# A change to a kernel

A Trainium2 kernel in raw Bass. Each change is traced through the code before it is run; then its result is given, and at the end why.

## The inputs

From the reference program:

~~~python
kernel_name = 'mk_flamingo_gated_d1_seqx_r4_57fc34'
~~~

The reference program's inputs, by name, type and shape:

~~~text
x: float32 [4, 512, 256]
ctx_2048: float32 [4, 512, 512]
mask_BxS2_ik0: int32 [4, 512]
g_xattn: float32 [1]
g_ffn: float32 [1]
L0_xattn_b: float32 [1]
L0_ffn_w_gate: int32 [768, 256]
L0_ffn_w_up: int32 [768, 256]
L0_ffn_w_down: int32 [256, 768]
~~~

## The kernel

This version passes the check below. Parts that the changes do not touch are left out, as marked.

~~~python
from contextlib import ExitStack
import concourse.bass as bass
from concourse import mybir
F32 = mybir.dt.float32
F16 = mybir.dt.float16
BF16 = mybir.dt.bfloat16
I32 = mybir.dt.int32
ALU = mybir.AluOpType
ACT = mybir.ActivationFunctionType
AX = mybir.AxisListType
P = 128
NH, DH = 8, 32
HG = P // DH
NG = NH // HG
NPART = 3
# ... lines 16 to 22 left out
SQUARES = 512
# ... lines 24 to 27 left out
WIDE = "wide_"
FILL_FROM = 1
ON_ACT = ((1, 1), (2, 0), (2, 1), (3, 0), (3, 1))
class Plan:
    def __init__(self, steps, n_early, early_banks, banks, emptied_by):
        self.emptied_by = emptied_by
        self.nth, self.of_kind, self.fill, self.who, self.rank = {}, {}, {}, [], []
        self.banks, self.before, last = [], [], {}
        for place, step in enumerate(steps):
# ... lines 37 to 41 left out
            if engine is not None:
                n = self.fill[step] = len(self.who)
                choice = early_banks if place < n_early else banks
                bank = choice[n % len(choice)]
# ... lines 46 to 50 left out
    def bank(self, step):
        return self.banks[self.fill[step]]
    def filled(self, step):
        return self.fill[step] + 1
    def emptied(self, step):
        n = self.fill[step]
        return self.emptied_by[self.who[n]], self.rank[n]
# ... lines 58 to 61 left out
        mine = [n for n, b in enumerate(self.banks) if b == bank]
# ... lines 63 to 65 left out
    if kind in ("mask_t", "k_stack", "flag_sum", "row_max", "attn_t", "k_block", "fill_t"):
        return "act" if kind == "k_stack" and step[1:] in ON_ACT else "dve"
    if kind in ("mask_rows", "max_t", "q_wide", "n_t"):
# ... lines 69 to 75 left out
def stats_of(which, r):
    first = r - r % 2
    return first if which == 1 and r in STATS_PAIRS.get((1, first), ()) else r
def halves_of(step):
    kind, which, r = step
# ... lines 81 to 83 left out
CODES = {"br": "bias_row", "mc": "mask_cast", "mt": "mask_t", "eb": "exp_bias", "fr": "fill_row", "ft": "fill_t",
         "wu": "warm_up", "wc": "w_cast", "wn": "w_turn", "sq": "squares", "ck": "check", "fs": "flag_sum",
         "ys": "y_scale", "sa": "stats1", "sb": "stats2", "na": "norm1", "nb": "norm2", "ha": "high1", "hb": "high2",
         "la": "low1", "lb": "low2", "du": "dup", "kp": "k_parts", "kr": "k_rest", "ks": "k_stack", "qs": "q_stack",
         "qn": "q_turn", "rm": "row_max", "mx": "max_t", "sc": "scores", "wo": "weigh_o", "wd": "weigh_d",
         "oc": "o_copy", "at": "attn_t", "nt": "n_t", "nn": "n_turn", "hi": "hidden", "pr": "product",
         "hs": "h_split", "do": "down", "fi": "finish", "jp": "jump"}
ORDER = {
    "sp": """
# ... lines 93 to 136 stand in the diff
    r, dot, i = (code[2:] or "0").partition(".")
    r, i = int(r), int(i or 0)
    b, half = divmod(r, 2)
    if name[-1] in "12" and name[:-1] in ("stats", "high", "low"):
        return name[:-1], int(name[-1]), r
    if name in ("q_stack", "attn_t"):
        return name, b, 2 * half + i
# ... lines 144 to 162 left out
def wide_steps(B, MT, NC):
    R = 2 * B
# ... lines 165 to 171 left out
        for half in range(2):
# ... lines 173 to 184 left out
def flamingo_block_kernel(nc, x, ctx, mask, g_xattn, g_ffn, attn_b, w_gate, w_up, w_down, out):
    B, S, D = x.shape
    SK = ctx.shape[1]
    HID = w_gate.shape[0]
    QT, NC, MT, KD = S // P, SK // P, HID // P, D // P
    LAST = NC - 1
    NT, R, SH = B * QT, 2 * B, S // 2
# ... lines 192 to 194 left out
    with stack:
        def sb(name, shape, dt):
            return stack.enter_context(nc.sbuf_tensor(name, shape, dt))
        def sem(name):
            return stack.enter_context(nc.semaphore(name))
        x_sb = sb("x_sb", [P, NT, D], F32)
        kv = sb("kv", [P, B, 2 * D], F32)
        kv_rest = sb("kv_rest", [P, LAST, 2 * D], F32)
        NLB = 4
        norm32 = sb("norm32", [P, NLB, 2, D], F32)
        norm16 = sb("norm16", [P, 2, 2, 2, D], F16)
        q_parts = sb("q_parts", [P, NLB, 2 * NH, 2, 2, DH], F16)
        k_parts = sb("k_parts", [P, 2, NH, 2, 2, DH], F16)
        q_stacks = sb("q_stacks", [P, B, QT, NH, P], F16)
# ... lines 209 to 215 stand in the diff
        w_d_t = sb("w_d_t", [P, KD, MT, P], F16)
        n_t16 = sb("n_t16", [P, 2, 2, 2 * KD, P], F16)
        NHB = 4
        tanh_h = sb("tanh_h", [P, 2, SH], F32)
# ... lines 220 to 231 stand in the diff
        neg_half = sb("neg_half", [P, 4], F32)
        gates = sb("gates", [P, 3], F32)
        tanh_g = sb("tanh_g", [P, 2], F32)
        y_scale = sb("y_scale", [P, 1], F32)
# ... lines 236 to 249 left out
        dump = kv_rest[:, 1:LAST, :].rearrange("p c d -> p (c d)").rearrange("p (b d) -> p b d", b=B)
        NZERO = B * NC + NSUMS
        checks = sb("checks", [P, NZERO + B], F32)
        verdict = sb("verdict", [1, 4], F32)
        wide_flag = sb("wide_flag", [1, 1], I32)
        max_c = sb("max_c", [P, QT, NH, NC], F32)
        neg_max = sb("neg_max", [P, QT, NH], F32)
# ... lines 257 to 263 stand in the diff
        neg_count = sb("neg_count", [1, NF], F32)
        share = sb("share", [1, NF], F32)
        fill_row = sb("fill_row", [P, NF, P], F16)
# ... lines 267 to 269 left out
        max_cols16 = sb("max_cols16", [P, QT, P], F16)
# ... lines 271 to 285 left out
        WORK, SCORES, O_BANK, HID_BANKS, Y_BANK = (0, 1), (2, 3), 4, (5, 6), 7
        def bank32(n):
            return ps[:, n, :]
# ... lines 289 to 294 left out
        def sums_at(wide):
            return bank32(HID_BANKS[0])[:, 0:SH] if wide else bank32(O_BANK)[:, SH:2 * SH]
        x_loaded = [sem(f"x_loaded{r}") for r in range(R)]
        kv_loaded = [sem(f"kv_loaded{b}") for b in range(B)]
        kv_rest_loaded = sem("kv_rest_loaded")
        mask_row_loaded, bias_row_ready = sem("mask_row_loaded"), sem("bias_row_ready")
        fill_row_ready = sem("fill_row_ready")
# ... lines 302 to 308 stand in the diff
        dve_done = sem("dve_done")
        mask_cast, bias_split = sem("mask_cast"), sem("bias_split")
        key_bias_ready, exp_bias_ready = sem("key_bias_ready"), sem("exp_bias_ready")
        checks_made, squares_summed = sem("checks_made"), sem("squares_summed")
        flag_ready = sem("flag_ready")
        k_high, k_low = sem("k_high"), sem("k_low")
        var_ready, rstd_ready = sem("var_ready"), sem("rstd_ready")
        normed1, normed2 = sem("normed1"), sem("normed2")
        norm_high, norm_low, q_doubled = sem("norm_high"), sem("norm_low"), sem("q_doubled")
        w_cast, w_wide_cast = sem("w_cast"), sem("w_wide_cast")
        work_filled = sem("work_filled")
# ... lines 320 to 330 stand in the diff
        stored = sem("stored")
        last_finished, last_stored = sem("last_finished"), sem("last_stored")
        narrow, steps, n_early = narrow_orders(NC)
        wide = wide_steps(B, MT, NC)
        plan = Plan(steps + wide, n_early, WORK + HID_BANKS, WORK, emptied_by)
# ... lines 336 to 338 left out
        def ln_slot(kind, which, r):
            pre = WIDE if kind.startswith(WIDE) else ""
            return norm_place[f"{pre}norm{which}", r] % NLB
        def norm_before(kind, which, r):
            pre = WIDE if kind.startswith(WIDE) else ""
# ... lines 344 to 352 left out
        def wait_norm_used(eng, kind, which, r):
            before = norm_before(kind, which, r)
# ... lines 355 to 361 left out
            elif w == 1:
                if (WIDE + "q_wide", p // 2, NG - 1) in plan.nth:
                    eng.wait_ge(work_filled, plan.filled((WIDE + "q_wide", p // 2, NG - 1)))
            else:
                eng.wait_ge(work_filled, plan.filled((WIDE + "n_t", p)))
# ... lines 367 to 381 left out
        def q_stack_out(step):
            _, b, qt = step
            return (q_stacks[:, b, qt, :, :],
                    bank16(plan.bank(step)).rearrange("p (h k) -> p h k", h=NH))
        def k_half_out(step):
            _, b, g = step
            return (k_stacks[:, b, g * HG:(g + 1) * HG, :],
                    bank32(plan.bank(step)).rearrange("p (h k) -> p h k", h=HG))
        def wide_weights_out(step):
            wh, part = divmod(step[1], 2)
            w, half = divmod(wh, 2)
            M2 = MT // 2
            got = bank32(plan.bank(step))[:, 0:M2 * P].rearrange("p (m k) -> p m k", m=M2)
# ... lines 395 to 406 left out
        def _(sp):
# ... lines 408 to 429 left out
            def run(steps):
                for step in steps:
# ... lines 432 to 456 left out
                    elif kind == "load":
# ... lines 458 to 460 left out
                        if b >= 1:
                            used = plan.nth[WIDE + "weigh_d", b - 1, 1, NG - 1, NC - 1]
                            sp.wait_ge(weighed, used + 1)
# ... lines 464 to 481 left out
            store_rows(R - 1, last_stored)
            sp.wait_ge(last_stored, 16)
            sp.wait_ge(stored, 16 * (R - 1))
# ... lines 485 to 505 stand in the diff
                for step in steps:
                    kind = step[0].removeprefix(WIDE)
                    if kind == "stats":
# ... lines 509 to 525 left out
                    elif kind == "norm2":
                        r = step[1]
                        slot = ln_slot(step[0], 2, r)
                        pre = step[0].replace("norm2", "stats")
                        pool.wait_ge(rstd_ready, plan.nth[pre, 2, r] + 1)
                        wait_norm_used(pool, step[0], 2, r)
                        for i in range(2):
                            ins = pool.tensor_scalar(norm32[:, slot, i, :], x_sb[:, 2 * r + i, :],
                                                     neg_mean[:, small(2, r), i:i + 1], rstd[:, small(2, r), i:i + 1],
                                                     ALU.add, ALU.mult)
# ... lines 536 to 538 left out
                        full, high, low = norm_parts(step)
                        pool.tensor_tensor(low, full, high, ALU.subtract).then_inc(norm_low, 1)
                    elif kind == "k_parts" and step[1]:
                        b = step[1]
# ... lines 543 to 554 stand in the diff
                        pool.wait_ge(h_high, n + 1)
                        pool.tensor_tensor(h16[:, r % 2, m, 1, :], h32[:, n % NHB, :], h16[:, r % 2, m, 0, :],
                                           ALU.subtract).then_inc(h_low, 1)
            mine = narrow["pool"]
# ... lines 559 to 567 left out
        def _(act):
            act.dma_start(mask_row[:, :, :], mask[:, LAST * P:SK].unsqueeze(0)).then_inc(mask_row_loaded, 16)
            act.dma_start(mask_raw[:, :], mask.rearrange("b (c k) -> (b c) k", k=P)).then_inc(mask_loaded, 16)
            act.wait_ge(pool_done, CONSTS)
            act.activation(max_sel16[:, :, :], head_rows[:, :].unsqueeze(2).to_broadcast((P, NH, P)), ACT.Copy
                           ).then_inc(selector_ready, 1)
            def run(steps):
                for step in steps:
                    kind, is_wide = step[0].removeprefix(WIDE), step[0].startswith(WIDE)
                    if kind == "high":
                        _, which, r = step
                        wait_normed(act, ("stats", which, r))
                        old = r - (NLB if which == 1 else 2)
                        if old >= 0:
                            if which == 2 and old in N_BY_DMA:
                                act.wait_ge(n_turned[old], 16)
                            elif which == 1 and old >= Q_BY_DMA:
                                act.wait_ge(q_turned[2 * old], 16)
                                act.wait_ge(q_turned[2 * old + 1], 16)
                            else:
                                act.wait_ge(work_filled, plan.filled(
                                    ("q_stack", old // 2, 2 * (old % 2) + 1) if which == 1 else ("n_t", old)))
                        full, high, _ = norm_parts(step)
                        act.activation(high, full, ACT.Copy).then_inc(norm_high, 1)
# ... lines 592 to 617 left out
                    elif kind == "squares":
# ... lines 619 to 621 left out
                        if i < NSUMS - 1:
                            w, part = divmod(i, MT * D // SQUARES)
# ... lines 624 to 633 left out
                    elif kind == "q_wide":
                        act.wait_ge(work_filled, plan.filled(step))
                        act.activation(q_wide[:, step[2], :], bank32(plan.bank(step)),
                                       ACT.Copy).then_inc(emptied_by["act"], 1)
                    elif kind == "max_t":
                        n = plan.nth[step]
                        act.wait_ge(work_filled, plan.filled(step))
                        if is_wide:
                            act.activation(max_rows[:, n % 2, :], bankb(plan.bank(step))[:, 0:SH],
                                           ACT.Copy).then_inc(emptied_by["act"], 1)
                        else:
                            act.activation(max_rows16[:, n % 2, :], bank16(plan.bank(step))[:, 0:SH],
                                           ACT.Copy).then_inc(emptied_by["act"], 1)
                    elif kind == "scores":
                        b, c, j = step[1], step[4], plan.nth[step]
                        act.wait_ge(scores_filled, j + 1)
                        act.wait_ge(key_bias_ready if is_wide else exp_bias_ready, 1)
                        if j >= NPB:
                            act.wait_ge(weighed, (j - NPB) // 2 + 1)
                        n = b * NC + c
# ... lines 654 to 683 stand in the diff
                        if r >= 2:
                            act.wait_ge(hid_filled, plan.nth[step[0].replace("n_t", "hidden"), r - 2, MT - 1] + 1)
                        if is_wide:
                            act.activation(n_t32[:, r % 2, :, :].rearrange("p k (t s) -> p k t s", t=2),
                                            bank32(plan.bank(step)).rearrange("p (k t s) -> p k t s", k=KD, t=2),
                                           ACT.Copy).then_inc(emptied_by["act"], 1)
                        else:
                            act.activation(n_t16[:, r % 2, :, :, :].rearrange("p t k s -> p k t s"),
                                            bank16(plan.bank(step)).rearrange("p (k t s) -> p k t s", k=2 * KD, t=2),
                                           ACT.Copy).then_inc(emptied_by["act"], 1)
# ... lines 694 to 700 left out
                    elif kind == "h_split":
                        _, r, m = step
# ... lines 703 to 706 left out
                        act.activation(h16[:, r % 2, m, 0, :], h32[:, n % NHB, :], ACT.Copy).then_inc(h_high, 1)
# ... lines 708 to 717 left out
        def _(dve):
            count = [0]
            def mine(ins):
                ins.then_inc(dve_done, 1)
                count[0] += 1
            def wait_mine():
                dve.wait_ge(dve_done, count[0])
# ... lines 725 to 763 left out
            def run(steps):
                for step in steps:
                    kind, is_wide = step[0].removeprefix(WIDE), step[0].startswith(WIDE)
                    if kind == "stats":
                        _, which, r = step
                        halves = halves_of(step)
                        if which == 1:
                            for h in halves:
# ... lines 772 to 778 stand in the diff
                        wait_mine()
                        for h in halves:
                            for i in range(2):
# ... lines 782 to 784 left out
                        if which == 2 or norm1_on_pool((step[0].replace("stats", "norm1"), r)):
                            mine(dve.tensor_scalar(neg_mean[:, at, :], mv[:, at, :, 0], -1.0, None, ALU.mult))
# ... lines 787 to 789 left out
                    elif kind == "norm1" and not norm1_on_pool(step):
                        r = step[1]
                        slot = ln_slot(step[0], 1, r)
                        dve.wait_ge(rstd_ready, plan.nth[step[0].replace("norm1", "stats"), 1, r] + 1)
# ... lines 794 to 796 left out
                        for i in range(2):
                            ins = dve.tensor_scalar(norm32[:, slot, i, :], x_sb[:, 2 * r + i, :],
                                                    mv[:, small(1, r), i, 0:1], rstd[:, small(1, r), i:i + 1],
                                                    ALU.subtract, ALU.mult)
                        ins.then_inc(normed1, 1)
                    elif kind == "dup":
                        r = step[1]
                        dve.wait_ge(norm_low, plan.nth["low", 1, r] + 1)
                        src, dst = (q_parts[:, r % NLB, :, a, :, :].rearrange("p h l d -> p h (l d)")
# ... lines 806 to 817 stand in the diff
                        mine(dve.reciprocal(share[:, :], neg_count[:, :]))
                        wait_mine()
                        dve.scalar_tensor_tensor(out=fill_row[0:1, :, :], in0=mask_row[:, FILL_FROM:B, :], scalar=1.0,
                                                 in1=share[:, :].unsqueeze(2).to_broadcast((1, NF, P)),
                                                 op0=ALU.subtract, op1=ALU.mult).then_inc(fill_row_ready, 1)
                    elif kind == "fill_t":
                        dve.wait_ge(work_filled, plan.filled(step))
                        dve.tensor_tensor(fillers[:, :, :],
                                          bank32(plan.bank(step))[:, 0:NF * P].rearrange("p (b k) -> p b k", b=NF),
                                          last_mask[:, FILL_FROM:B].unsqueeze(2).to_broadcast((P, NF, P)),
                                          ALU.mult).then_inc(emptied_by["dve"], 1)
# ... lines 829 to 842 left out
                    elif kind == "k_parts":
                        b = step[1]
                        dve.wait_ge(kv_loaded[b], 16)
                        full, high, _ = key_parts(b)
                        if b >= 2:
                            dve.wait_ge(work_filled, plan.filled(("k_stack", b - 2) if b - 2 < FILL_FROM else ("k_stack", b - 2, 1)))
# ... lines 849 to 891 left out
                    elif kind == "k_block":
                        _, b, c, g = step
# ... lines 894 to 898 left out
                        ins.then_inc(emptied_by["dve"], 1)
                    elif kind == "row_max":
                        _, b, c, qt, g = step
                        dve.wait_ge(work_filled, plan.filled(step))
                        h, first = 2 * b + qt // 2, qt % 2 == 0 and g == 0
# ... lines 904 to 908 left out
                        else:
                            if first and h == 0:
                                dve.wait_ge(zeros_written, 1)
                            if first and h >= 2:
                                dve.wait_ge(work_filled, plan.filled(("max_t", h - 2)))
                            dst = max_cols16[:, qt, g * HG:(g + 1) * HG]
                        dve.tensor_reduce(dst, bank32(plan.bank(step)).rearrange("p (h k) -> p h k", h=HG),
                                          AX.X, ALU.max, negate=not is_wide).then_inc(emptied_by["dve"], 1)
                    elif kind == "max_split":
# ... lines 918 to 920 left out
                        dve.wait_ge(*plan.emptied((row_max, b, LAST, 2 * (h % 2) + 1, NG - 1)))
                        before = plan.of_kind["max_t"][plan.nth[WIDE + "max_t", h] - 2]
                        dve.wait_ge(work_filled, plan.filled(before))
# ... lines 924 to 929 left out
                        wait_mine()
                        mine(dve.tensor_copy(max_parts[:, qts, 1, :], max_rest[:, qts, :]))
                        wait_mine()
# ... lines 933 to 953 stand in the diff
                        got = bank32(HID_BANKS[n % 2])
                        dve.wait_ge(tanh_done, n + 1)
                        mine(dve.scalar_tensor_tensor(out=gated[:, n % 2, :], in0=tanh_h[:, n % 2, :], scalar=1.0,
                                                      in1=got[:, 0:SH], op0=ALU.add, op1=ALU.mult))
                        wait_mine()
                        if is_wide:
# ... lines 960 to 966 left out
                        dve.scalar_tensor_tensor(out=dst, in0=got[:, SH:2 * SH],
                                                 scalar=0.5 * W_SCALE * W_SCALE * H_SHRINK, in1=gated[:, n % 2, :],
                                                 op0=ALU.mult, op1=ALU.mult).then_inc(h_made, 1)
# ... lines 970 to 993 left out
        def _(pe):
# ... lines 995 to 999 left out
            def open_work(step):
                last = plan.last_user(step)
# ... lines 1002 to 1004 left out
            def run(steps):
                for step in steps:
                    kind, is_wide = step[0].removeprefix(WIDE), step[0].startswith(WIDE)
                    of = lambda name: step[0].replace(kind, name)
# ... lines 1009 to 1029 left out
                    elif kind == "q_stack":
                        _, b, qt = step
# ... lines 1032 to 1061 left out
                    elif kind == "w_wide":
                        wh, part = divmod(step[1], 2)
                        w, half = divmod(wh, 2)
# ... lines 1065 to 1071 left out
                    elif kind == "q_wide":
                        _, b, g = step
# ... lines 1074 to 1080 left out
                    elif kind == "k_block":
                        _, b, c, g = step
# ... lines 1083 to 1087 left out
                    elif kind == "row_max":
                        _, b, c, qt, g = step
# ... lines 1090 to 1118 left out
                    elif kind == "max_t":
# ... lines 1120 to 1123 left out
                        else:
                            pe.wait_ge(*plan.emptied(("row_max", h // 2, LAST, 2 * (h % 2) + 1, NG - 1)))
# ... lines 1126 to 1131 left out
                        ins.then_inc(work_filled, 1)
                    elif kind == "scores":
                        _, b, half, g, c, pair = step
                        j = plan.nth[step]
                        if j == 0 or is_wide:
                            pe.wait_ge(selector_ready, 2 if is_wide else 1)
                        if j >= 2:
                            pe.wait_ge(exp_done, j - 1)
                        pe.wait_ge(*plan.emptied((of("max_t"), 2 * b + half)))
                        rows = plan.nth[of("max_t"), 2 * b + half] % 2
                        at = slice(half * SH, (half + 1) * SH)
                        for i in range(2):
# ... lines 1144 to 1151 left out
                            ins = pe.matmul(dst, (max_sel if is_wide else max_sel16)[:, h, :],
                                            (max_rows if is_wide else max_rows16)[:, rows, :], start=False, stop=True,
                                            skip_group_check=True)
                        ins.then_inc(scores_filled, 1)
                    elif kind in ("weigh_o", "weigh_d"):
                        _, b, half, g, c = step
                        values = kind == "weigh_o"
# ... lines 1159 to 1170 stand in the diff
                            pr = probs[:, (j0 + j // 2) % NPB, (j % 2) * SH:(j % 2 + 1) * SH]
                            if values:
                                ins = pe.matmul(bank32(O_BANK)[part, 0:SH],
                                                chunk_kv(b, c)[:, D + h * DH:D + (h + 1) * DH], pr,
# ... lines 1175 to 1194 stand in the diff
                    elif kind == "n_t":
                        r = step[1]
                        n = open_work(step)
                        if is_wide:
                            pe.wait_ge(normed2, plan.nth[of("norm2"), r] + 1)
# ... lines 1200 to 1213 left out
                        ins.then_inc(work_filled, 1)
                    elif kind == "hidden":
                        _, r, m = step
                        n = plan.nth[step]
                        if m == 0:
                            if not is_wide and r in N_BY_DMA:
                                pe.wait_ge(n_turned[r], 16)
                            else:
                                pe.wait_ge(*plan.emptied((of("n_t"), r)))
                            if r == 0:
                                if is_wide:
                                    for i in range(12):
                                        pe.wait_ge(*plan.emptied((of("w_wide"), i)))
                                    pe.wait_ge(o_copied, len(plan.of_kind["o_copy"]))
# ... lines 1228 to 1247 left out
                    elif kind == "down":
                        _, r, m = step
# ... lines 1250 to 1283 left out
_OUTS = [((4, 512, 256), 'float32')]
def kernel(**inputs):
# ... lines 1286 to 1300 left out
    got = tuple(r.results[0][f"out_{i}_dram"] for i in range(len(_OUTS)))
    return got[0]
~~~

## The check

Each version is built for the chip and then run in the instruction-level simulator with its race detector on. The run must end, and the outputs must be finite and agree with the reference within bounds. A version can fail by a data race, a semaphore race, a deadlock, NaN or inf, wrong values, a read of memory that it has not written, or a refusal by the build. The simulator fills memory that was never written with NaN and refuses most reads of bytes that still belong to an earlier tile.

## Change 1, to the kernel above

~~~diff
--- before.py
+++ after.py
@@ -93,44 +93,43 @@
         qn2 wn0 qn3 wn1 wn2 nn0 qn4 qn5 nn1 nn2 qn6 fi0 nn3 qn7 nn4 fi1 nn5 nn6 fi2 fi3 fi4 fi5 fi6 fi7""",
     "pe": """
         wu1 mt ft wu2 wu5 qs0.0 ks0 qs0.1 wu0 qs1.0 rm0.0 rm0.1 rm0.2 rm0.3 wu4 rm1.0 rm1.1 mx0 qs1.1 wu7 sc0.0 sc0.1
-        sc0.2 sc0.3 wo0.0 rm1.2 rm1.3 wo0.1 wd0.0 wd0.1 mx1 ks1.0 ks1.1 sc1.0 at0.0 at0.1 sc1.1 sc1.2 rm2.0 rm2.1 wo1.0
-        sc1.3 rm2.2 wu3 rm2.3 rm3.0 rm3.1 wo1.1 wd1.0 wd1.1 mx2 wu6 sc2.0 rm3.2 at1.0 sc2.1 rm3.3 at1.1 sc2.2 sc2.3
-        wo2.0 mx3 ks2.0 hi0.0 hi0.1 wo2.1 wd2.0 wd2.1 hi0.2 hi0.3 sc3.0 sc3.1 hi0.4 at2.0 hi0.5 at2.1 sc3.2 do0.0 hi1.0
-        hi1.1 wo3.0 sc3.3 ks2.1 hi1.2 rm4.0 rm4.1 hi1.3 wo3.1 wd3.0 wd3.1 hi1.4 rm4.2 do0.1 at3.0 hi1.5 rm4.3 do0.2
-        ks3.0 do0.3 mx4 do0.4 do0.5 sc4.0 at3.1 hi2.0 sc4.1 hi2.1 sc4.2 sc4.3 wo4.0 hi2.2 rm5.0 rm5.1 hi2.3 rm5.2 wo4.1
-        wd4.0 wd4.1 hi2.4 rm5.3 do1.0 do1.1 do1.2 at4.0 at4.1 hi2.5 mx5 hi3.0 ks3.1 sc5.0 hi3.1 sc5.1 do1.3 hi3.2 sc5.2
-        rm6.0 rm6.1 hi3.3 do1.4 do1.5 sc5.3 hi3.4 wo5.0 hi3.5 wo5.1 wd5.0 wd5.1 rm6.2 rm6.3 hi4.0 hi4.1 do2.0 do2.1
-        at5.0 mx6 hi4.2 sc6.0 sc6.1 rm7.0 rm7.1 hi4.3 hi4.4 at5.1 sc6.2 do2.2 rm7.2 rm7.3 do2.3 sc6.3 wo6.0 mx7 hi4.5
-        sc7.0 sc7.1 wo6.1 wd6.0 wd6.1 do2.4 sc7.2 sc7.3 at6.0 wo7.0 at6.1 do2.5 wo7.1 wd7.0 wd7.1 do3.0 fs hi5.0 hi5.1
-        at7.0 do3.1 at7.1 hi5.2 hi5.3 do3.2 do3.3 hi5.4 hi5.5 do3.4 do3.5 hi6.0 hi6.1 do4.0 do4.1 do4.2 hi6.2 hi6.3 nt7
-        do4.3 hi6.4 hi6.5 do4.4 do4.5 hi7.0 hi7.1 do5.0 do5.1 do5.2 hi7.2 do5.3 do5.4 do5.5 hi7.3 hi7.4 do6.0 do6.1
-        hi7.5 do6.2 do6.3 do6.4 do6.5 do7.0 do7.1 do7.2 do7.3 do7.4 do7.5""",
+        sc0.2 sc0.3 wo0.0 wd0.0 rm1.2 rm1.3 wo0.1 wd0.1 mx1 ks1.0 ks1.1 sc1.0 at0.0 at0.1 sc1.1 sc1.2 rm2.0 rm2.1
+        wo1.0 wd1.0 sc1.3 rm2.2 wu3 rm2.3 rm3.0 rm3.1 wo1.1 wd1.1 mx2 wu6 sc2.0 rm3.2 at1.0 sc2.1 rm3.3 at1.1 sc2.2
+        sc2.3 wo2.0 wd2.0 mx3 ks2.0 hi0.0 hi0.1 wo2.1 wd2.1 hi0.2 hi0.3 sc3.0 sc3.1 hi0.4 at2.0 hi0.5 at2.1 sc3.2
+        do0.0 hi1.0 hi1.1 wo3.0 wd3.0 sc3.3 ks2.1 hi1.2 rm4.0 rm4.1 hi1.3 wo3.1 wd3.1 hi1.4 rm4.2 do0.1 at3.0 hi1.5
+        rm4.3 do0.2 ks3.0 do0.3 mx4 do0.4 do0.5 sc4.0 at3.1 hi2.0 sc4.1 hi2.1 sc4.2 sc4.3 wo4.0 wd4.0 hi2.2 rm5.0
+        rm5.1 hi2.3 rm5.2 wo4.1 wd4.1 hi2.4 rm5.3 do1.0 do1.1 do1.2 at4.0 at4.1 hi2.5 mx5 hi3.0 ks3.1 sc5.0 hi3.1
+        sc5.1 do1.3 hi3.2 sc5.2 rm6.0 rm6.1 hi3.3 do1.4 do1.5 sc5.3 hi3.4 wo5.0 wd5.0 hi3.5 wo5.1 wd5.1 rm6.2 rm6.3
+        hi4.0 hi4.1 do2.0 do2.1 at5.0 mx6 hi4.2 sc6.0 sc6.1 rm7.0 rm7.1 hi4.3 hi4.4 at5.1 sc6.2 do2.2 rm7.2 rm7.3
+        do2.3 sc6.3 wo6.0 wd6.0 mx7 hi4.5 sc7.0 sc7.1 wo6.1 wd6.1 do2.4 sc7.2 sc7.3 at6.0 wo7.0 wd7.0 at6.1 do2.5
+        wo7.1 wd7.1 do3.0 fs hi5.0 hi5.1 at7.0 do3.1 at7.1 hi5.2 hi5.3 do3.2 do3.3 hi5.4 hi5.5 do3.4 do3.5 hi6.0 hi6.1
+        do4.0 do4.1 do4.2 hi6.2 hi6.3 nt7 do4.3 hi6.4 hi6.5 do4.4 do4.5 hi7.0 hi7.1 do5.0 do5.1 do5.2 hi7.2 do5.3
+        do5.4 do5.5 hi7.3 hi7.4 do6.0 do6.1 hi7.5 do6.2 do6.3 do6.4 do6.5 do7.0 do7.1 do7.2 do7.3 do7.4 do7.5""",
     "dve": """
         sa0 fr kp0 sa1 na0 mc na1 kr0 du0 br mt ft du1 ks0 kp1 sa2 rm0.0 rm0.1 rm0.2 rm0.3 sa4 rm1.0 eb kp2 rm1.1 du2
-        sa6 rm1.2 rm1.3 ks1.0 du3 at0.0 at0.1 rm2.0 sb0 kp3 rm2.1 rm2.2 rm2.3 du4 rm3.0 rm3.1 rm3.2 at1.0 rm3.3 at1.1
-        sb1 du5 pr0.0 pr0.1 pr0.2 pr0.3 pr0.4 pr0.5 at2.0 at2.1 pr1.0 pr1.1 sb2 rm4.0 rm4.1 pr1.2 pr1.3 rm4.2 at3.0
-        rm4.3 pr1.4 pr1.5 ys at3.1 fi0 sb3 pr2.0 du6 pr2.1 rm5.0 pr2.2 pr2.3 rm5.1 du7 rm5.2 rm5.3 pr2.4 at4.0 at4.1
-        pr2.5 pr3.0 sb4 pr3.1 pr3.2 pr3.3 fi1 rm6.0 rm6.1 pr3.4 pr3.5 rm6.2 rm6.3 pr4.0 pr4.1 ck at5.0 pr4.2 rm7.0
-        rm7.1 pr4.3 at5.1 rm7.2 rm7.3 sb5 pr4.4 pr4.5 at6.0 at6.1 fi2 sb6 fs pr5.0 pr5.1 at7.0 at7.1 pr5.2 pr5.3 sb7
-        pr5.4 pr5.5 fi3 pr6.0 pr6.1 pr6.2 pr6.3 pr6.4 pr6.5 fi4 pr7.0 pr7.1 pr7.2 fi5 pr7.3 pr7.4 pr7.5 fi6 jp fi7""",
+        sa6 oc0.0 rm1.2 rm1.3 oc0.1 ks1.0 du3 at0.0 at0.1 rm2.0 sb0 kp3 rm2.1 oc1.0 rm2.2 rm2.3 du4 rm3.0 rm3.1 oc1.1
+        rm3.2 at1.0 rm3.3 at1.1 sb1 du5 oc2.0 pr0.0 pr0.1 oc2.1 pr0.2 pr0.3 pr0.4 pr0.5 at2.0 at2.1 pr1.0 pr1.1 sb2
+        rm4.0 rm4.1 oc3.0 pr1.2 pr1.3 rm4.2 at3.0 rm4.3 oc3.1 pr1.4 pr1.5 ys at3.1 fi0 sb3 pr2.0 du6 pr2.1 rm5.0 oc4.0
+        pr2.2 pr2.3 rm5.1 du7 rm5.2 rm5.3 oc4.1 pr2.4 at4.0 at4.1 pr2.5 pr3.0 sb4 pr3.1 pr3.2 pr3.3 fi1 rm6.0 rm6.1
+        pr3.4 oc5.0 pr3.5 oc5.1 rm6.2 rm6.3 pr4.0 pr4.1 ck at5.0 pr4.2 rm7.0 rm7.1 pr4.3 at5.1 rm7.2 rm7.3 sb5 pr4.4
+        oc6.0 pr4.5 oc6.1 at6.0 oc7.0 at6.1 fi2 sb6 oc7.1 fs pr5.0 pr5.1 at7.0 at7.1 pr5.2 pr5.3 sb7 pr5.4 pr5.5 fi3
+        pr6.0 pr6.1 pr6.2 pr6.3 pr6.4 pr6.5 fi4 pr7.0 pr7.1 pr7.2 fi5 pr7.3 pr7.4 pr7.5 fi6 jp fi7""",
     "act": """
-        ha0 ha1 qs0.0 qs0.1 qs1.0 wc0 ha2 wc1 mx0 qs1.1 sc0.0 sc0.1 sc0.2 ha3 sc0.3 oc0.0 ha4 wc2 mx1 oc0.1 sc1.0 ks1.1
-        sq0 sc1.1 sq1 sc1.2 sc1.3 oc1.0 sq2 ha5 hb0 mx2 oc1.1 sc2.0 ha6 sc2.1 sq3 oc2.0 mx3 sc2.2 sc2.3 hi0.0 ks2.0
-        hi0.1 ha7 hb1 hi0.2 hs0.0 hs0.1 hi0.3 oc2.1 sc3.0 hs0.2 hi0.4 hi0.5 sc3.1 hs0.3 hs0.4 hs0.5 hi1.0 hi1.1 sc3.2
-        ks2.1 sc3.3 hs1.0 oc3.0 hi1.2 hs1.1 hi1.3 sq4 hb2 hs1.2 oc3.1 sq5 hi1.4 hs1.3 hi1.5 ks3.0 mx4 sc4.0 hi2.0 sc4.1
-        sq6 sc4.2 hi2.1 hs1.4 sc4.3 hs1.5 oc4.0 hi2.2 hb3 hs2.0 hi2.3 oc4.1 hs2.1 hs2.2 hs2.3 hi2.4 hs2.4 hi2.5 mx5
-        hi3.0 sc5.0 hi3.1 ks3.1 hs2.5 sc5.1 hs3.0 hi3.2 sc5.2 hb4 sq7 hi3.3 sc5.3 hi3.4 hs3.1 oc5.0 sq8 hi3.5 sq9 hs3.2
-        hs3.3 hs3.4 oc5.1 hs3.5 hi4.0 hi4.1 mx6 hs4.0 hi4.2 sc6.0 sc6.1 hi4.3 hs4.1 sc6.2 sc6.3 hi4.4 mx7 oc6.0 hs4.2
-        sc7.0 hi4.5 sc7.1 hb5 oc6.1 hs4.3 sc7.2 sc7.3 oc7.0 hs4.4 hs4.5 oc7.1 hi5.0 hi5.1 hb6 hi5.2 hi5.3 hs5.0 hs5.1
-        hi5.4 hs5.2 hi5.5 hs5.3 hi6.0 hs5.4 hi6.1 hb7 hs5.5 hi6.2 hs6.0 hi6.3 hs6.1 nt7 hi6.4 hs6.2 hi6.5 hs6.3 hs6.4
-        hi7.0 hs6.5 hs7.0 hi7.1 hi7.2 hi7.3 hi7.4 hs7.1 hs7.2 hs7.3 hi7.5 hs7.4 hs7.5""",
+        ha0 ha1 qs0.0 qs0.1 qs1.0 wc0 ha2 wc1 mx0 qs1.1 sc0.0 sc0.1 sc0.2 ha3 sc0.3 ha4 wc2 mx1 sc1.0 ks1.1 sq0 sc1.1
+        sq1 sc1.2 sc1.3 sq2 ha5 hb0 mx2 sc2.0 ha6 sc2.1 sq3 mx3 sc2.2 sc2.3 hi0.0 ks2.0 hi0.1 ha7 hb1 hi0.2 hs0.0
+        hs0.1 hi0.3 sc3.0 hs0.2 hi0.4 hi0.5 sc3.1 hs0.3 hs0.4 hs0.5 hi1.0 hi1.1 sc3.2 ks2.1 sc3.3 hs1.0 hi1.2 hs1.1
+        hi1.3 sq4 hb2 hs1.2 sq5 hi1.4 hs1.3 hi1.5 ks3.0 mx4 sc4.0 hi2.0 sc4.1 sq6 sc4.2 hi2.1 hs1.4 sc4.3 hs1.5 hi2.2
+        hb3 hs2.0 hi2.3 hs2.1 hs2.2 hs2.3 hi2.4 hs2.4 hi2.5 mx5 hi3.0 sc5.0 hi3.1 ks3.1 hs2.5 sc5.1 hs3.0 hi3.2 sc5.2
+        hb4 sq7 hi3.3 sc5.3 hi3.4 hs3.1 sq8 hi3.5 sq9 hs3.2 hs3.3 hs3.4 hs3.5 hi4.0 hi4.1 mx6 hs4.0 hi4.2 sc6.0 sc6.1
+        hi4.3 hs4.1 sc6.2 sc6.3 hi4.4 mx7 hs4.2 sc7.0 hi4.5 sc7.1 hb5 hs4.3 sc7.2 sc7.3 hs4.4 hs4.5 hi5.0 hi5.1 hb6
+        hi5.2 hi5.3 hs5.0 hs5.1 hi5.4 hs5.2 hi5.5 hs5.3 hi6.0 hs5.4 hi6.1 hb7 hs5.5 hi6.2 hs6.0 hi6.3 hs6.1 nt7 hi6.4
+        hs6.2 hi6.5 hs6.3 hs6.4 hi7.0 hs6.5 hs7.0 hi7.1 hi7.2 hi7.3 hi7.4 hs7.1 hs7.2 hs7.3 hi7.5 hs7.4 hs7.5""",
     "pool": """
-        sa0 sa1 la0 la1 sa2 na2 kp1 na3 la2 sa4 na4 la3 sa6 la4 at0.0 at0.1 na5 sb0 nb0 na6 lb0 kp2 la5 at1.0 at1.1
-        na7 sb1 nb1 lb1 la6 hs0.0 hs0.1 kp3 hs0.2 hs0.3 at2.0 hs0.4 at2.1 hs0.5 sb2 nb2 lb2 hs1.0 at3.0 hs1.1 hs1.2
-        hs1.3 la7 at3.1 sb3 nb3 hs1.4 hs1.5 lb3 hs2.0 hs2.1 hs2.2 hs2.3 hs2.4 at4.0 at4.1 sb4 nb4 hs2.5 lb4 hs3.0
-        hs3.1 hs3.2 hs3.3 hs3.4 at5.0 hs3.5 hs4.0 hs4.1 at5.1 sb5 nb5 lb5 hs4.2 hs4.3 at6.0 at6.1 hs4.4 sb6 nb6 hs4.5
-        lb6 at7.0 at7.1 hs5.0 hs5.1 sb7 hs5.2 hs5.3 nb7 hs5.4 lb7 hs5.5 hs6.0 hs6.1 hs6.2 hs6.3 hs6.4 hs6.5 hs7.0
-        hs7.1 hs7.2 hs7.3 hs7.4 hs7.5""",
+        sa0 sa1 la0 la1 sa2 na2 kp1 na3 la2 sa4 na4 la3 sa6 la4 na5 sb0 nb0 na6 lb0 kp2 la5 na7 sb1 nb1 lb1 la6 hs0.0
+        hs0.1 kp3 hs0.2 hs0.3 hs0.4 hs0.5 sb2 nb2 lb2 hs1.0 hs1.1 hs1.2 hs1.3 la7 sb3 nb3 hs1.4 hs1.5 lb3 hs2.0 hs2.1
+        hs2.2 hs2.3 hs2.4 sb4 nb4 hs2.5 lb4 hs3.0 hs3.1 hs3.2 hs3.3 hs3.4 hs3.5 hs4.0 hs4.1 sb5 nb5 lb5 hs4.2 hs4.3
+        hs4.4 sb6 nb6 hs4.5 lb6 hs5.0 hs5.1 sb7 hs5.2 hs5.3 nb7 hs5.4 lb7 hs5.5 hs6.0 hs6.1 hs6.2 hs6.3 hs6.4 hs6.5
+        hs7.0 hs7.1 hs7.2 hs7.3 hs7.4 hs7.5""",
 }
 def step_of(code, c):
     name = CODES[code[:2]]
@@ -209,7 +208,7 @@
         k_stacks = sb("k_stacks", [P, B, NH, P], F16)
         NPB = 8
         probs = sb("probs", [P, NPB, 2 * SH], F32)
-        o_sb = sb("o_sb", [P, 2, NG + 1, SH], F32)
+        o_sb = sb("o_sb", [P, 2, NG, SH], F32)
         w_raw = sb("w_raw", [P, 3, MT * D], I32)
         w16 = sb("w16", [P, 3, MT * D], F16)
         w_gu_t = sb("w_gu_t", [P, 2, MT, KD, P], F16)
@@ -220,12 +219,10 @@
         gated = sb("gated", [P, 2, SH], F32)
         h32 = sb("h32", [P, NHB, SH], F32)
         h16 = sb("h16", [P, 2, MT, 2, SH], F16)
-        attn = sb("attn", [P, 2, D], F32)
         ident32 = sb("ident32", [P, P], F32)
         ident16 = sb("ident16", [P, P], F16)
         identb = sb("identb", [P, P], BF16)
-        ones32 = sb("ones32", [P, 1], F32)
-        sum_cols = sb("sum_cols", [P, NG, DH], F32)
+        ones32 = sb("ones32", [P, DH], F32)
         head_rows = sb("head_rows", [P, NH], BF16)
         max_sel = sb("max_sel", [P, NH, P], BF16)
         ones_b = sb("ones_b", [P, P], BF16)
@@ -257,7 +254,7 @@
         max_rest = sb("max_rest", [P, QT, NH], F32)
         max_cols = sb("max_cols", [P, QT, P], BF16)
         max_rows = sb("max_rows", [P, 2, SH], BF16)
-        recip = sb("recip", [P, 2, NH], F32)
+        recip = sb("recip", [P, 2, SH], F32)
         mask_row = sb("mask_row", [1, B, P], I32)
         bias_row = sb("bias_row", [P, FILL_FROM, P], BF16)
         NF = B - FILL_FROM
@@ -302,7 +299,7 @@
         mask_loaded, gates_loaded = sem("mask_loaded"), sem("gates_loaded")
         w_loaded = [sem(f"w_loaded{i}") for i in range(3)]
         pool_done = sem("pool_done")
-        CONSTS = 15 + NPART
+        CONSTS = 13 + NPART
         selector_ready = sem("selector_ready")
         zeros_written = sem("zeros_written")
         tanh_ready = sem("tanh_ready")
@@ -320,11 +317,10 @@
         emptied_by = {"dve": sem("work_emptied_dve"), "act": sem("work_emptied_act")}
         max_split = sem("max_split")
         scores_filled, exp_done = sem("scores_filled"), sem("exp_done")
-        o_summed, weighed, o_copied = sem("o_summed"), sem("weighed"), sem("o_copied")
+        weighed, summed_inverse, o_copied = sem("weighed"), sem("summed_inverse"), sem("o_copied")
         q_turned = {t: sem(f"q_turned{t}") for t in range(2 * Q_BY_DMA, 2 * R)}
         n_turned = {r: sem(f"n_turned{r}") for r in N_BY_DMA}
         w_turned = [sem(f"w_turned{i}") for i in range(3)]
-        x1_ready = sem("x1_ready")
         hid_filled, tanh_done, h_made = sem("hid_filled"), sem("tanh_done"), sem("h_made")
         h_high, h_low, down_done = sem("h_high"), sem("h_low"), sem("down_done")
         y_read = sem("y_read")
@@ -485,21 +481,19 @@
         @block.gpsimd
         def _(pool):
             pool.memset(ones_b[:, :], 1.0).then_inc(pool_done, 1)
-            for m in (bias_row[:, :, :], fill_row[:, :, :], ident32[:, :], ident16[:, :], identb[:, :], sum_cols[:, :, :]):
+            for m in (bias_row[:, :, :], fill_row[:, :, :], ident32[:, :], ident16[:, :], identb[:, :]):
                 pool.memset(m, 0.0).then_inc(pool_done, 1)
             pool.memset(neg_half[:, :], -0.5).then_inc(pool_done, 1)
             pool.memset(ones32[:, :], 1.0).then_inc(pool_done, 1)
             pool.memset(ones16[:, :], 1.0).then_inc(pool_done, 1)
             pool.memset(head_rows[:, :], 0.0).then_inc(pool_done, 1)
-            pool.wait_ge(pool_done, 11)
+            pool.wait_ge(pool_done, 10)
             for m in (ident32, ident16, identb):
                 pool.affine_select(out=m[:, :], in_=m[:, :], compare_op=ALU.not_equal, fill=1.0, base=0,
                                    pattern=[[-1, P]], channel_multiplier=1).then_inc(pool_done, 1)
-            pool.affine_select(out=sum_cols[:, :, :], in_=sum_cols[:, :, :], compare_op=ALU.not_equal, fill=1.0,
-                               base=0, pattern=[[-1, NG], [1, DH]], channel_multiplier=0).then_inc(pool_done, 1)
             for part in range(NPART):
                 if part:
-                    pool.wait_ge(pool_done, 15 + part)
+                    pool.wait_ge(pool_done, 13 + part)
                 pool.affine_select(out=head_rows[:, :], in_=head_rows[:, :], compare_op=ALU.not_equal, fill=1.0,
                                    base=-NH * part, pattern=[[-1, NH]], channel_multiplier=1).then_inc(pool_done, 1)
             def run(steps):
@@ -543,12 +537,6 @@
                         pool.wait_ge(k_high, b + 1)
                         full, high, low = key_parts(b)
                         pool.tensor_tensor(low, full, high, ALU.subtract).then_inc(k_low, 1)
-                    elif kind == "attn_t":
-                        n = plan.nth[step]
-                        t = step[1] * QT + step[2]
-                        pool.wait_ge(*plan.emptied(step))
-                        pool.tensor_tensor(x_sb[:, t, :], x_sb[:, t, :], attn[:, n % 2, :],
-                                           ALU.add).then_inc(x1_ready, 1)
                     elif kind == "h_split":
                         _, r, m = step
                         n = r * MT + m
@@ -654,30 +642,6 @@
                         act.activation(probs[:, j % NPB, :], bank32(SCORES[j % 2]), ACT.Exp,
                                        bias=key_bias[:, n:n + 1] if is_wide else exp_bias[:, b:b + 1]
                                        ).then_inc(exp_done, 1)
-                    elif kind == "o_copy":
-                        _, b, half, g = step
-                        n = plan.nth[step]
-                        act.wait_ge(o_summed, n + 1)
-                        if n >= 2 * NG and g == 0:
-                            pb, ph = plan.of_kind["o_copy"][n - 2 * NG][1:3]
-                            pre = plan.of_kind["o_copy"][n - 2 * NG][0].replace("o_copy", "attn_t")
-                            if (pre, pb, 2 * ph + 1) in plan.nth:
-                                act.wait_ge(work_filled, plan.filled((pre, pb, 2 * ph + 1)))
-                        buf = (n // NG) % 2
-                        if g < NG - 1:
-                            act.activation(o_sb[:, buf, g, :], bank32(O_BANK)[:, 0:SH], ACT.Copy
-                                           ).then_inc(o_copied, 1)
-                        else:
-                            last = (step[0].replace("o_copy", "weigh_d"), b, half, g, LAST)
-                            act.wait_ge(weighed, plan.nth[last] + 1)
-                            if is_wide:
-                                act.activation(o_sb[:, buf, NG, :], sums_at(True), ACT.Copy)
-                                act.activation(o_sb[:, buf, g, :], bank32(O_BANK)[:, 0:SH], ACT.Copy
-                                               ).then_inc(o_copied, 1)
-                            else:
-                                act.activation(o_sb[:, buf, g:g + 2, :],
-                                               bank32(O_BANK).rearrange("p (g s) -> p g s", g=2), ACT.Copy
-                                               ).then_inc(o_copied, 1)
                     elif kind == "n_t":
                         r = step[1]
                         act.wait_ge(work_filled, plan.filled(step))
@@ -772,7 +736,7 @@
                                 dve.wait_ge(x_loaded[h], 32 if is_wide else 16)
                         else:
                             attn_t = (step[0].replace("stats", "attn_t"), r // 2, 2 * (r % 2) + 1)
-                            dve.wait_ge(x1_ready, plan.nth[attn_t] + 1)
+                            dve.wait_ge(*plan.emptied(attn_t))
                         for h in halves:
                             for i in range(2):
                                 mine(dve.bn_stats(stats[:, small(which, h), i, :], x_sb[:, 2 * h + i, :]))
@@ -806,12 +770,12 @@
                                     for a in range(2))
                         dve.tensor_copy(dst, src).then_inc(q_doubled, 1)
                     elif kind == "bias_row":
-                        dve.wait_ge(pool_done, 11)
+                        dve.wait_ge(pool_done, 10)
                         dve.wait_ge(mask_row_loaded, 16)
                         dve.tensor_scalar(bias_row[0:1, :, :], mask_row[:, 0:FILL_FROM, :], -SHUT_OUT, SHUT_OUT, ALU.mult, ALU.add
                                           ).then_inc(bias_row_ready, 1)
                     elif kind == "fill_row":
-                        dve.wait_ge(pool_done, 11)
+                        dve.wait_ge(pool_done, 10)
                         dve.wait_ge(mask_row_loaded, 16)
                         mine(dve.tensor_reduce(neg_count[:, :], mask_row[:, FILL_FROM:B, :], AX.X, ALU.add, negate=True))
                         wait_mine()
@@ -933,21 +897,25 @@
                         dve.tensor_tensor(max_parts[:, qts, 2, :], max_rest[:, qts, :], max_parts[:, qts, 1, :],
                                           ALU.subtract).then_inc(max_split, 1)
                     elif kind == "attn_t":
+                        t = step[1] * QT + step[2]
+                        dve.wait_ge(work_filled, plan.filled(step))
+                        if plan.nth[step] == 0:
+                            dve.wait_ge(tanh_ready, 1)
+                        dve.scalar_tensor_tensor(out=x_sb[:, t, :], in0=bank32(plan.bank(step))[:, 0:D],
+                                                 scalar=tanh_g[:, 0:1], in1=x_sb[:, t, :],
+                                                 op0=ALU.mult, op1=ALU.add).then_inc(emptied_by["dve"], 1)
+                    elif kind == "o_copy":
+                        _, b, half, g = step
                         n = plan.nth[step]
-                        got = bank32(plan.bank(step))
-                        dve.wait_ge(work_filled, plan.filled(step))
-                        if n == 0:
-                            dve.wait_ge(tanh_ready, 1)
-                        if n >= 2:
-                            dve.wait_ge(x1_ready, n - 1)
-                        sums = got[:, NG * P:(NG + 1) * P].rearrange("p (j d) -> p d j", d=DH)[:, 0:NG, :]
-                        mine(dve.reciprocal(recip[:, n % 2, :].rearrange("p (g j) -> p g j", g=NG), sums))
-                        wait_mine()
-                        dve.scalar_tensor_tensor(
-                            out=attn[:, n % 2, :].rearrange("p (h d) -> p h d", d=DH),
-                            in0=got[:, 0:NG * P].rearrange("p (h d) -> p h d", d=DH), scalar=tanh_g[:, 0:1],
-                            in1=recip[:, n % 2, :].unsqueeze(2).to_broadcast((P, NH, DH)),
-                            op0=ALU.mult, op1=ALU.mult).then_inc(emptied_by["dve"], 1)
+                        dve.wait_ge(weighed, plan.nth[step[0].replace("o_copy", "weigh_d"), b, half, g, LAST] + 1)
+                        dve.reciprocal(recip[:, n % 2, :], sums_at(is_wide)).then_inc(summed_inverse, 1)
+                        if n >= 2 * NG:
+                            o_step, pb, ph, _ = plan.of_kind["o_copy"][n - 2 * NG]
+                            old = (o_step.replace("o_copy", "attn_t"), pb, 2 * ph + 1)
+                            dve.wait_ge(work_filled, plan.filled(old))
+                        dve.wait_ge(summed_inverse, n + 1)
+                        dve.tensor_tensor(o_sb[:, (n // NG) % 2, g, :], bank32(O_BANK)[:, 0:SH], recip[:, n % 2, :],
+                                          ALU.mult).then_inc(o_copied, 1)
                     elif kind == "product":
                         _, r, m = step
                         n = plan.nth[step]
@@ -1159,12 +1127,9 @@
                         first, last = not is_wide or c == 0, c == LAST
                         j0 = plan.nth[of("scores"), b, half, g, c, 0]
                         pe.wait_ge(exp_done, j0 + 2)
-                        if first or not values:
-                            before = plan.nth[of("o_copy"), b, half, g]
-                            if values and before:
-                                pe.wait_ge(o_copied, before)
-                            if not values and before > g:
-                                pe.wait_ge(o_copied, before - g)
+                        before = plan.nth[of("o_copy"), b, half, g]
+                        if first and before:
+                            pe.wait_ge(o_copied, before)
                         for j in range(HG):
                             h = g * HG + j
                             part = slice(j * DH, (j + 1) * DH)
@@ -1175,20 +1140,18 @@
                                                 start=first, stop=last, tile_position=(0, j * DH),
                                                 skip_group_check=True)
                             else:
-                                ins = pe.matmul(sums_at(is_wide)[part, :], sum_cols[:, g, :], pr,
-                                                start=(is_wide and g == 0 and c == 0), stop=(last and g == NG - 1),
+                                ins = pe.matmul(sums_at(is_wide)[part, :], ones32[:, :], pr,
+                                                start=(is_wide and first), stop=last,
                                                 tile_position=(0, j * DH), skip_group_check=True)
                         if not values:
                             ins.then_inc(weighed, 1)
-                        elif last:
-                            ins.then_inc(o_summed, 1)
                     elif kind == "attn_t":
                         _, b, qt = step
                         n = open_work(step)
                         copied = plan.nth[of("o_copy"), b, qt // 2, NG - 1]
                         pe.wait_ge(o_copied, copied + 1)
                         at = slice((qt % 2) * P, (qt % 2 + 1) * P)
-                        for g in range(NG + 1):
+                        for g in range(NG):
                             ins = pe.transpose(bank32(n)[:, g * P:(g + 1) * P],
                                                o_sb[:, (copied // NG) % 2, g, at], ident32[:, :])
                         ins.then_inc(work_filled, 1)
~~~

### Trace

1. Hunks in diff order.
   - `ORDER["pe"]`: each `wd` now directly follows its own `wo`.
   - `ORDER["dve"]`: gains sixteen `oc` codes. `ORDER["act"]` loses them, and `ORDER["pool"]` loses all `at` codes.
   - `o_sb` goes from NG+1 to NG slices. `attn` and `sum_cols` are gone, and `ones32` grows from [P,1] to [P,DH].
   - `recip` goes from [P,2,NH] to [P,2,SH].
   - `CONSTS` goes from 15 to 13 plus NPART, and the 11s become 10.
   - Semaphores `o_summed` and `x1_ready` are removed and `summed_inverse` is added.
   - Pool: the `sum_cols` memset and select, and the `attn_t` add, are removed.
   - ScalarE: `o_copy` removed. VectorE: `stats` waits on `plan.emptied(attn_t)`, `attn_t` writes `x_sb`, and `o_copy` is new.
   - TensorE: `weigh_*` waits and start flags change, and the `attn_t` transposes cover NG slices.

2. Constants. The memsets are 1 + 5 + 4 = 10, so `pool.wait_ge(pool_done, 10)` matches. Three selects give 13, and the parts give 16 = `CONSTS`. The wait `13 + part` also matches.

3. Space. `attn` frees 2048 bytes per partition, `o_sb` frees 2048 and `sum_cols` 256. `recip` adds 1984 and `ones32` 124. The total shrinks.

4. Do the sums come out right in PSUM? On the narrow path `first` is true, so `weigh_o` uses start=True on quadrant j of bank 4. The Trainium skill's PSUM page says this clears the written bits of that whole bank on that quadrant. `weigh_d` then writes columns 256:512 with `start=(is_wide and first)`, which is False, and therefore overwrites. The stationary operand `ones32[:, :]` is [128,32], so each of the 32 rows of quadrant j holds the sum for head j. With the order `wo0.0 wd0.0 wo0.1 wd0.1`, each group gets fresh sums. On the wide path the sums have their own bank and start at c == 0. The values are sound.

5. New VectorE operands. `reciprocal` has one PSUM input. The `tensor_tensor` takes `bank32(O_BANK)` from PSUM and `recip` from SBUF. The `attn_t` instruction takes PSUM plus `x_sb`. Each has one PSUM tensor input, which is legal.

6. Is `recip` read before it lands? `dve.wait_ge(summed_inverse, n + 1)` stands between the two instructions. Could reciprocal n+2 overwrite what n still reads? It follows `weighed` for n+2, whose matmuls followed `pe.wait_ge(o_copied, before)` with before = n+2. That closes the reuse, and also the bank 4 collision with TensorE.

7. VectorE now writes `x_sb`, while Pool reads it in `norm1`. The data of `attn_t` for r depends on norm1 of r through high/low, scores, exp and weigh, so the order is transitive. The norm2 read on Pool follows `rstd_ready`, which follows the statistics. VectorE begins those after `dve.wait_ge(*plan.emptied(attn_t))`.

8. Emptying order on the VectorE counter: `rm4.2 at3.0 rm4.3 at3.1` on both queues, `rm7.1 at5.1 rm7.2` on both, and `at6.1 fs at7.0` on both. These agree. The ranking lines themselves are left out.

9. `ones32` may also be used in left-out lines, for example the flag sum. Whether those slice one column is not shown, so nothing is concluded from it.

10. Can VectorE now stall, with `o_copy` on the same queue as `attn_t`? Two waits matter. TensorE `attn_t`: `copied = plan.nth[of("o_copy"), b, qt // 2, NG - 1]` and `pe.wait_ge(o_copied, copied + 1)`. VectorE `attn_t`: `dve.wait_ge(work_filled, plan.filled(step))`. So on VectorE both `ocr.0` and `ocr.1` must precede `atr.0`.
    - r = 0: `oc0.0 rm1.2 rm1.3 oc0.1 ks1.0 du3 at0.0`. `copied` is 1, the wait is for 2, and it is met.
    - r = 1: `oc1.0 ... oc1.1 rm3.2 at1.0`. The wait for 4 is met.
    - r = 2: `oc2.0 pr0.0 pr0.1 oc2.1 ... at2.0`. The wait for 6 is met. `oc2.1` has n = 5, and its wait on old attn_t (0,1) is `at0.1`, filled long before.
    - r = 3: `rm4.0 rm4.1 oc3.0 pr1.2 pr1.3 rm4.2 at3.0 rm4.3 oc3.1`. Here `at3.0` comes before `oc3.1`.

11. Decode r = 3. `b, half = divmod(3, 2)` gives (1, 1), and `return name, b, 2 * half + i` makes `at3.0` the step (attn_t, 1, 2). On TensorE qt // 2 = 1, so `copied` = nth of (o_copy, 1, 1, 1). That is the eighth copy, index 7, and the wait is `o_copied >= 8`.

12. Who supplies the eighth increment? Only `.then_inc(o_copied, 1)` in VectorE's `o_copy`, since the ScalarE block is removed. Before `at3.0`, VectorE has issued oc0.0, 0.1, 1.0, 1.1, 2.0, 2.1 and 3.0, which is seven. The eighth, `oc3.1`, sits two codes behind `at3.0`.

13. Does TensorE reach the wait? Its list runs `wo3.0 wd3.0 sc3.3 ks2.1 hi1.2 rm4.0 rm4.1 hi1.3 wo3.1 wd3.1 hi1.4 rm4.2 do0.1 at3.0`. `wo3.1` needs o_copied >= 7, which `oc3.0` gives. At `at3.0` TensorE waits for 8 while VectorE waits for the `work_filled` that `at3.0` posts after its transposes. Both queues issue in order, so neither can pass. Before the change `oc3.1` was on ScalarE, ahead of `mx4`, independent of VectorE's queue.

14. The remaining rows: `oc4.1` precedes `at4.0`; `oc5.1` precedes `at5.0`; `oc6.0 pr4.5 oc6.1 at6.0`; and `oc7.1` precedes `at7.0`. Only r = 3 is inverted. The body of `narrow_orders` is left out; the printed orders are taken as issued.

15. Weighing. No data race or wrong value was found in the printed lines, and the flag-sum use of `ones32` stays open. The cycle between VectorE's `at3.0` and TensorE's `at3.0` through `oc3.1` holds on every schedule, because no other engine increments `o_copied`. The forecast is a deadlock about midway through the narrow path.

Verdict before the run: it deadlocks (chance of passing: 4 in 100).

### Result

The version deadlocked.

~~~text
DeadlockException: Deadlock detected!
simulate(): machine quiescent with 29 timeline(s) still parked — deadlock:
  core 0 I-2067: parked on SemWait { wait: SyncWait { sync_type: semaphore, id: 144, ant_name: Some("work_filled"), wait_mode: sem_ge_imm, wait_value: Some(41), wait_reg: None }, receive_overhead_ns: 7 }
  core 0 I-322: parked on SemWait { wait: SyncWait { sync_type: semaphore, id: 135, ant_name: Some("var_ready"), wait_mode: sem_ge_imm, wait_value: Some(9), wait_reg: None }, receive_overhead_ns: 35 }
  core 0 I-4165: parked on SemWait { wait: SyncWait { sync_type: semaphore, id: 152, ant_name: Some("o_copied"), wait_mode: sem_ge_imm, wait_value: Some(8), wait_reg: None }, receive_overhead_ns: 29 }
[cut]
~~~

## Trying a fix

Steps 10 to 13 found it: the parked `o_copied` wait for 8 is TensorE's at `at3.0`; `work_filled` 41 is that step's fill, counted through the printed TensorE list. The repair needs `oc3.1` before `at3.0`; directly after `rm4.2`, TensorE has already issued `wd3.1`. The message is cut.

~~~diff
--- before.py
+++ after.py
@@ -110,5 +110,5 @@
         sa6 oc0.0 rm1.2 rm1.3 oc0.1 ks1.0 du3 at0.0 at0.1 rm2.0 sb0 kp3 rm2.1 oc1.0 rm2.2 rm2.3 du4 rm3.0 rm3.1 oc1.1
         rm3.2 at1.0 rm3.3 at1.1 sb1 du5 oc2.0 pr0.0 pr0.1 oc2.1 pr0.2 pr0.3 pr0.4 pr0.5 at2.0 at2.1 pr1.0 pr1.1 sb2
-        rm4.0 rm4.1 oc3.0 pr1.2 pr1.3 rm4.2 at3.0 rm4.3 oc3.1 pr1.4 pr1.5 ys at3.1 fi0 sb3 pr2.0 du6 pr2.1 rm5.0 oc4.0
+        rm4.0 rm4.1 oc3.0 pr1.2 pr1.3 rm4.2 oc3.1 at3.0 rm4.3 pr1.4 pr1.5 ys at3.1 fi0 sb3 pr2.0 du6 pr2.1 rm5.0 oc4.0
         pr2.2 pr2.3 rm5.1 du7 rm5.2 rm5.3 oc4.1 pr2.4 at4.0 at4.1 pr2.5 pr3.0 sb4 pr3.1 pr3.2 pr3.3 fi1 rm6.0 rm6.1
         pr3.4 oc5.0 pr3.5 oc5.1 rm6.2 rm6.3 pr4.0 pr4.1 ck at5.0 pr4.2 rm7.0 rm7.1 pr4.3 at5.1 rm7.2 rm7.3 sb5 pr4.4
~~~

`oc3.1` then needs only `wd3.1`, which TensorE issues before `rm4.2`, and the old `at1.1`, filled long before. It gives the eighth increment, so both sides of `at3.0` pass. No count or space changes, and the order of work-bank emptyings stays. The other seven rows already have both copies first. The risk is a race or wrong value behind the deadlock, in later rows or left-out lines such as the flag sum; the printed orders show none. Chance of passing: 88 in 100.

The patched version passed the check.

The run confirms the one-code move: the deadlock is gone, and no race or wrong value showed behind it. The patched version was not run on a chip. It cures the fault, keeps the whole change, and gives up only having `rm4.3` ahead of `oc3.1` on VectorE; no other row is inverted. The count of 41 fills was handed in as plain fact, though part of the lines that say which kinds take a work bank is left out.

## Why change 1 failed

The deciding rule is in the code: each engine runs its list in order, and only VectorE's `o_copy` increments `o_copied`. Before the change `oc3.1` ran on ScalarE, off the queue that `at3.0` blocks. The Trainium skill's page on debugging hangs names unsatisfiable semaphore waits as a cause of hangs, so a chip would hang too (not run).

The trace in hindsight. Steps 10 to 13 decided it, and the run of the patched version bears them out.

Step 13 is false in "independent of VectorE's queue". The old ScalarE `oc3.1` stood behind `hb2`, whose data needs VectorE's `sb2`, and behind `wd3.1`, which follows `rm4.0` and `rm4.1` on TensorE. What held was that it did not stand behind `at3.0`.

Step 14 took the printed orders as issued while `narrow_orders` is left out; the message's values and the passing run support that. Step 8 left the ranking lines unseen. Step 9's doubt about unseen uses of `ones32` is settled only for what the simulator ran, by the patched version, which keeps that tensor as the change made it; whether that run took the wide path is not shown. The trace named no second fault, and the run showed none.

To carry over. When a step moves to another engine's in-order list, check that every moved increment which a wait on that list needs, also through another engine, comes earlier on the list, and that the moved step's own waits need nothing later on it. Do this for every row, since here only one of eight was inverted.
